# Chunk body: re-spacing of the expert stages across the job list, expert work issued before TensorE waits, half of the clipped-error chain moved to GpSimd, and a merged output projection

A Trainium2 kernel in raw Bass, reviewed for correctness before it was run.

## The reference

~~~python
import numpy as np
import jax
import jax.numpy as jnp
def _softmax(x, axis=-1):
    return jax.nn.softmax(x, axis=axis)
def _gelu(x):
    return jax.nn.gelu(x, approximate=True)
def _silu(x):
    return jax.nn.silu(x)
def _sigmoid(x):
    return jax.nn.sigmoid(x)
def _layernorm(x, axis=-1, eps=1e-05):
    m = jnp.mean(x, axis=axis, keepdims=True)
    v = jnp.var(x, axis=axis, keepdims=True)
    return (x - m) / jnp.sqrt(v + eps)
def _scatter_add(tgt, idx, src, axis=0):
    return tgt.at[idx].add(src)
def _segment_sum(src, seg, n):
    return jax.ops.segment_sum(src, seg, n)
kernel_name = 'mk_sandwich_d1_jaxref_r4_667b44'
def setup_inputs(seed: int=0):
    np.random.seed(seed)
    _w = jnp.asarray
    def _L0_attn_setup():
        import jax, jax.numpy as jnp
        import numpy as np
        B, T, DM, H, DH = (4, 512, 256, 16, 64)
        DI = H * DH
        CLIP = 1.0
        LN_EPS = 1e-05
        key = jax.random.key(seed)
        ks = jax.random.split(key, 9)
        def xav(k, shape):
            lim = float(np.sqrt(6.0 / (shape[0] + shape[1])))
            return jax.random.uniform(k, shape, jnp.float32, -lim, lim)
        def kai(k, shape):
            lim = float(1.0 / np.sqrt(shape[1]))
            return jax.random.uniform(k, shape, jnp.float32, -lim, lim)
        return {'x': jax.random.normal(ks[0], (B, T, DM), jnp.float32), 'Wq': xav(ks[1], (DI, DM)), 'Wk': xav(ks[2], (DI, DM)), 'Wv': xav(ks[3], (DI, DM)), 'Wa': kai(ks[4], (DI, DM)), 'ba': jnp.full((DI,), 3.0, jnp.float32), 'Wb': kai(ks[5], (H, DM)), 'bb': jnp.zeros((H,), jnp.float32), 'Wg': kai(ks[6], (H, DM)), 'bg': jnp.zeros((H,), jnp.float32), 'WaR': kai(ks[7], (DI, DM)), 'baR': jnp.full((DI,), 3.0, jnp.float32), 'Wo': xav(ks[8], (DM, DI)), 'ln_w': jnp.ones((DM,), jnp.float32), 'ln_b': jnp.zeros((DM,), jnp.float32)}
    _L0_attn_in = _L0_attn_setup()
    def _L0_ffn_setup():
        import jax, jax.numpy as jnp
        import numpy as np
        H = 256
        I = 128
        E = 64
        G = 8
        TOPK_GROUP = 4
        K = 8
        I_SH = 256
        SCALE = 2.5
        def _route(x, router_w, e_bias):
            T = x.shape[0]
            scores = jax.nn.sigmoid(x.astype(jnp.float32) @ router_w.T.astype(jnp.float32))
            sfc = jax.lax.stop_gradient(scores) + e_bias[None, :]
            group_scores = jax.lax.top_k(sfc.reshape(T, G, E // G), 2)[0].sum(-1)
            _, gidx = jax.lax.top_k(group_scores, TOPK_GROUP)
            gmask = jax.nn.one_hot(gidx, G, dtype=sfc.dtype).sum(1)
            smask = jnp.repeat(gmask, E // G, axis=1)
            masked = jnp.where(smask > 0, sfc, 0.0)
            _, topk_idx = jax.lax.top_k(masked, K)
            w = jnp.take_along_axis(scores, topk_idx, axis=1)
            w = w / (w.sum(-1, keepdims=True) + 1e-20)
            return (topk_idx, w * SCALE)
        key = jax.random.key(seed)
        ks = jax.random.split(key, 9)
        s = 0.02
        return {'hidden_states': jax.random.normal(ks[0], (2, 256, H), jnp.float32), 'router_w': jax.random.normal(ks[1], (E, H), jnp.float32) * s, 'e_bias': jnp.zeros((E,), jnp.float32), 'Wg': jax.random.normal(ks[2], (E, H, I), jnp.float32) * s, 'Wu': jax.random.normal(ks[3], (E, H, I), jnp.float32) * s, 'Wd': jax.random.normal(ks[4], (E, I, H), jnp.float32) * s, 'SWg': jax.random.normal(ks[5], (H, I_SH), jnp.float32) * s, 'SWu': jax.random.normal(ks[6], (H, I_SH), jnp.float32) * s, 'SWd': jax.random.normal(ks[7], (I_SH, H), jnp.float32) * s}
    _L0_ffn_in = _L0_ffn_setup()
    _d = {'L0_attn_x': _L0_attn_in['x'], 'L0_attn_Wq': _L0_attn_in['Wq'], 'L0_attn_Wk': _L0_attn_in['Wk'], 'L0_attn_Wv': _L0_attn_in['Wv'], 'L0_attn_Wa': _L0_attn_in['Wa'], 'L0_attn_ba': _L0_attn_in['ba'], 'L0_attn_Wb': _L0_attn_in['Wb'], 'L0_attn_bb': _L0_attn_in['bb'], 'L0_attn_Wg': _L0_attn_in['Wg'], 'L0_attn_bg': _L0_attn_in['bg'], 'L0_attn_WaR': _L0_attn_in['WaR'], 'L0_attn_baR': _L0_attn_in['baR'], 'L0_attn_Wo': _L0_attn_in['Wo'], 'L0_attn_ln_w': _L0_attn_in['ln_w'], 'L0_attn_ln_b': _L0_attn_in['ln_b'], 'L0_ffn_router_w': _L0_ffn_in['router_w'], 'L0_ffn_e_bias': _L0_ffn_in['e_bias'], 'L0_ffn_Wg': _L0_ffn_in['Wg'], 'L0_ffn_Wu': _L0_ffn_in['Wu'], 'L0_ffn_Wd': _L0_ffn_in['Wd'], 'L0_ffn_SWg': _L0_ffn_in['SWg'], 'L0_ffn_SWu': _L0_ffn_in['SWu'], 'L0_ffn_SWd': _L0_ffn_in['SWd']}
    _x0 = _d['L0_attn_x']
    _d['L0_attn_x'] = jax.random.normal(jax.random.fold_in(jax.random.key(seed), 1), (2, 2048, 256), dtype=_x0.dtype)
    del _x0
    return _d
def reference(L0_attn_x, L0_attn_Wq, L0_attn_Wk, L0_attn_Wv, L0_attn_Wa, L0_attn_ba, L0_attn_Wb, L0_attn_bb, L0_attn_Wg, L0_attn_bg, L0_attn_WaR, L0_attn_baR, L0_attn_Wo, L0_attn_ln_w, L0_attn_ln_b, L0_ffn_router_w, L0_ffn_e_bias, L0_ffn_Wg, L0_ffn_Wu, L0_ffn_Wd, L0_ffn_SWg, L0_ffn_SWu, L0_ffn_SWd):
    def _L0_attn_ref(x, Wq, Wk, Wv, Wa, ba, Wb, bb, Wg, bg, WaR, baR, Wo, ln_w, ln_b):
        import jax, jax.numpy as jnp
        import numpy as np
        B, T, DM, H, DH = (4, 512, 256, 16, 64)
        DI = H * DH
        CLIP = 1.0
        LN_EPS = 1e-05
        Bs, Ts, _ = x.shape
        residual = x
        mu = jnp.mean(x, -1, keepdims=True)
        var = jnp.mean((x - mu) ** 2, -1, keepdims=True)
        xn = (x - mu) / jnp.sqrt(var + LN_EPS) * ln_w + ln_b
        q = (xn @ Wq.T).reshape(Bs, Ts, H, DH)
        k = (xn @ Wk.T).reshape(Bs, Ts, H, DH)
        v = (xn @ Wv.T).reshape(Bs, Ts, H, DH)
        alpha = jax.nn.sigmoid(xn @ Wa.T + ba).reshape(Bs, Ts, H, DH)
        aR = jax.nn.sigmoid(xn @ WaR.T + baR).reshape(Bs, Ts, H, DH)
        beta = jax.nn.sigmoid(xn @ Wb.T + bb)
        gamma = jax.nn.sigmoid(xn @ Wg.T + bg)
        tm = lambda a: jnp.moveaxis(a, 1, 0)
        xs = (tm(q), tm(k), tm(v), tm(alpha), tm(aR), tm(beta), tm(gamma))
        S0 = jnp.zeros((Bs, H, DH, DH), x.dtype)
        def step(carry, inp):
            S, R = carry
            q_t, k_t, v_t, a_t, aR_t, b_t, g_t = inp
            kn = k_t / jnp.maximum(jnp.linalg.norm(k_t, axis=-1, keepdims=True), 1e-12)
            pred = jnp.einsum('bhji,bhj->bhi', S, kn)
            r = jnp.clip(v_t - pred, -CLIP, CLIP)
            S = a_t[..., None] * S
            kp = jnp.einsum('bhd,bhde->bhe', kn, S)
            S = S + b_t[..., None, None] * kn[..., None] * (v_t - kp)[..., None, :]
            o = jnp.einsum('bhji,bhj->bhi', S, q_t)
            R = aR_t[..., None] * R
            kpR = jnp.einsum('bhd,bhde->bhe', kn, R)
            R = R + g_t[..., None, None] * kn[..., None] * (r - kpR)[..., None, :]
            o = o + jnp.einsum('bhji,bhj->bhi', R, q_t)
            return ((S, R), o)
        _, os = jax.lax.scan(step, (S0, S0), xs)
        out = jnp.moveaxis(os, 0, 1).reshape(Bs, Ts, DI) @ Wo.T
        return out + residual
    def _L0_ffn_ref(hidden_states, router_w, e_bias, Wg, Wu, Wd, SWg, SWu, SWd):
        import jax, jax.numpy as jnp
        import numpy as np
        H = 256
        I = 128
        E = 64
        G = 8
        TOPK_GROUP = 4
        K = 8
        I_SH = 256
        SCALE = 2.5
        def _route(x, router_w, e_bias):
            T = x.shape[0]
            scores = jax.nn.sigmoid(x.astype(jnp.float32) @ router_w.T.astype(jnp.float32))
            sfc = jax.lax.stop_gradient(scores) + e_bias[None, :]
            group_scores = jax.lax.top_k(sfc.reshape(T, G, E // G), 2)[0].sum(-1)
            _, gidx = jax.lax.top_k(group_scores, TOPK_GROUP)
            gmask = jax.nn.one_hot(gidx, G, dtype=sfc.dtype).sum(1)
            smask = jnp.repeat(gmask, E // G, axis=1)
            masked = jnp.where(smask > 0, sfc, 0.0)
            _, topk_idx = jax.lax.top_k(masked, K)
            w = jnp.take_along_axis(scores, topk_idx, axis=1)
            w = w / (w.sum(-1, keepdims=True) + 1e-20)
            return (topk_idx, w * SCALE)
        orig_shape = hidden_states.shape
        x = hidden_states.reshape(-1, orig_shape[-1])
        T = x.shape[0]
        topk_idx, topk_w = _route(x, router_w, e_bias)
        coef = jnp.zeros((T, E), topk_w.dtype).at[jnp.arange(T)[:, None], topk_idx].add(topk_w)
        g = jnp.einsum('th,ehi->tei', x, Wg)
        u = jnp.einsum('th,ehi->tei', x, Wu)
        h = jax.nn.silu(g) * u * coef[:, :, None]
        moe_out = jnp.einsum('tei,eih->th', h, Wd)
        shared = jax.nn.silu(x @ SWg) * (x @ SWu) @ SWd
        return (moe_out + shared).reshape(orig_shape)
    x = L0_attn_x
    x = x + _layernorm(_L0_attn_ref(_layernorm(x, axis=-1), L0_attn_Wq, L0_attn_Wk, L0_attn_Wv, L0_attn_Wa, L0_attn_ba, L0_attn_Wb, L0_attn_bb, L0_attn_Wg, L0_attn_bg, L0_attn_WaR, L0_attn_baR, L0_attn_Wo, L0_attn_ln_w, L0_attn_ln_b), axis=-1)
    x = x + _layernorm(_L0_ffn_ref(_layernorm(x, axis=-1), L0_ffn_router_w, L0_ffn_e_bias, L0_ffn_Wg, L0_ffn_Wu, L0_ffn_Wd, L0_ffn_SWg, L0_ffn_SWu, L0_ffn_SWd), axis=-1)
    return x
_drawn_inputs = setup_inputs
def setup_inputs(seed=0):
    import zlib
    import numpy as np
    out = dict(_drawn_inputs(seed))
    spreads = {'L0_attn_ba': (3.0, 0.2),
     'L0_attn_bb': (0.0, 0.1),
     'L0_attn_bg': (0.0, 0.1),
     'L0_attn_baR': (3.0, 0.2),
     'L0_attn_ln_w': (1.0, 0.2),
     'L0_attn_ln_b': (0.0, 0.1),
     'L0_ffn_e_bias': (0.0, 0.1)}
    factors = {}
    for name, (base, spread) in spreads.items():
        noise = np.random.default_rng([zlib.crc32(name.encode()), seed]).standard_normal(out[name].shape)
        drawn = base * np.exp(spread * noise) if base else spread * noise
        out[name] = jnp.asarray(drawn.astype(out[name].dtype))
    for name, factor in factors.items():
        out[name] = (out[name] * factor).astype(out[name].dtype)
    return out
~~~

## The kernel before

This version passed the check below.

Parts that the change does not touch are left out, as marked.

~~~python
from contextlib import ExitStack
import concourse.bass as bass
from concourse import mybir
ALU = mybir.AluOpType
ACT = mybir.ActivationFunctionType
F32 = mybir.dt.float32
AX_X = mybir.AxisListType.X
P = 128
C = 64
NB = 3
Q = 32
LEVELS = 4
EPS = 1e-5
K_TINY = 1e-24
STREAMS = [(0, 0), (1, 0), (0, 1), (1, 1)]
E = 64
G = 8
SCALE = 2.5
BIG = 3.0e38
RUN = 22
GROUPS = [range(0, 16), range(16, 32), range(32, 49), range(49, 66)]
SMALL = {"V": "act", "KT": "act", "A": "dve", "PQ": "dve", "RQ": "dve", "Y": "dve", "N": "act", "Z": "act", "X": "act",
         "KS": "dve", "KR": "dve", "U": "act", "PR": "dve", "W": "act", "O": "act", "SU": "dve", "RU": "dve",
         "OUT": "dve"}
WIDE = {"SB": "dve", "RT": "act", "RL": "act", "XT": "act", "a": "dve", "r": "dve", "k": "act", "q": "act"}
def order_of_jobs(chunk, front):
    if not chunk:
        return [("RT", ""), ("RL", "")]
    jobs = [("SB", ""), ("V", "0"), ("V", "1")] + [("KT", f"{g}{h}") for g in range(2) for h in range(2)]
    jobs += [("A", f"{g}{h}") for g, h in STREAMS] + [("RT", "")] + [("PQ", str(i)) for i in range(4)]
    jobs += [("RL", ""), ("RQ", "0"), ("RQ", "1")] + [("XT", "")] * front
    for l in range(1, LEVELS + 1):
        for g in range(2):
            jobs += [("Y", f"{l}{g}")] + [("arkq"[l - 1], str(g))] * front
        jobs += [("N", f"{l}{g}") for g in range(2)]
    for kind in ("Z", "X", "KS", "KR", "U", "PR", "W", "O", "SU", "RU"):
        jobs += [(kind, "0"), (kind, "1")]
    return jobs + [("OUT", "")]
class Order:
    def __init__(self, chunk, front, experts):
        jobs = order_of_jobs(chunk, front)
        self.experts = experts
        self.base = [i * (len(jobs) - 4) // max(len(experts), 1) for i in range(len(experts))]
        self.end = len(jobs) + 3
        self.place = {kind + i: n for n, (kind, i) in enumerate(jobs)}
        self.engine, self.emptied, self.done, self.before = {}, {}, {}, {}
        for table, banks in ((SMALL, NB), (WIDE, 1)):
            mine = [(kind, kind + i) for kind, i in jobs if kind in table]
            for n, (kind, name) in enumerate(mine):
                self.engine[name] = table[kind]
                self.done[name] = n + 1
                self.before[name] = mine[n - banks][1] if n >= banks else None
                self.emptied[name] = sum(table[k] == table[kind] for k, _ in mine[:n + 1])
class Tensors:
    pass
def semaphores(nc, ctx, names):
    sems = {n: ctx.enter_context(nc.semaphore(n)) for n in names}
    return sems, [sems[n] for n in names]
def alloc_attention(nc, ctx):
    t = Tensors()
    def sb(name, shape):
        return ctx.enter_context(nc.sbuf_tensor(name, shape, F32))
    t.wq, t.wk, t.wa, t.war = (sb(n, [P, 2, 1024]) for n in ("wq", "wk", "wa", "war"))
    t.wv = sb("wv", [P, 2, 2, 512])
    t.wo = sb("wo", [P, 8, 256])
    t.wbg = sb("wbg", [P, 2, 2, 16])
    t.gate_bias = sb("gate_bias", [P, 2, 8])
# ... lines 68 to 75 left out
    t.restart = ctx.enter_context(nc.sbuf_tensor("restart", [P, 1024], mybir.dt.bfloat16))
# ... lines 77 to 95 left out
    t.bg = sb("bg", [P, 2, 16])
    t.bn, t.nbn2 = sb("bn", [P, 2, 16]), sb("nbn2", [P, 2, 16])
    t.L = [sb("L_s", [P, 16, C]), sb("L_r", [P, 16, C])]
    t.T = [sb("T_s", [P, 16, Q]), sb("T_r", [P, 16, Q])]
# ... lines 100 to 105 left out
    t.B, t.U = t.L
    t.BR = sb("BR", [P, 16, C])
    t.rw, t.e_bias = sb("rw", [P, 2, E]), sb("e_bias", [P, E])
    t.xf, t.xfs = sb("xf", [P, 256]), sb("xfs", [P, 2, P])
    t.xfT_new, t.xfT = sb("xfT_new", [P, 2, 5, P]), sb("xfT", [P, 2, 4, P])
    t.coef_new, t.coef = sb("coef_new", [P, 5, E]), sb("coef", [P, 4, E + 2])
    t.acc = sb("acc", [P, 4, 256])
    t.wg, t.wu, t.wd = sb("wg", [P, 2, 2, P]), sb("wu", [P, 2, 2, P]), sb("wd", [P, 2, 256])
    t.coef_run = sb("coef_run", [P, 4, RUN])
    t.h = sb("h", [P, 512])
    t.score, t.sfc, t.work = sb("score", [P, E]), sb("sfc", [P, E]), sb("work", [P, E])
    t.top = sb("top", [P, G, 8])
    t.gsum, t.gtop, t.grep, t.gmask = (sb(n, [P, 8]) for n in ("gsum", "gtop", "group_rep", "gmask"))
    t.wsum = sb("wsum", [P, 2])
    t.fin_stats, t.fin_mv, t.fin_tmp = sb("fin_stats", [P, 4, 6]), sb("fin_mv", [P, 4, 2]), sb("fin_tmp", [P, 6, 4])
    t.ps = [ctx.enter_context(nc.psum_tensor(f"bank{i}", [P, 512], F32)) for i in range(8)]
    names = ["consts_loaded", "x_loaded", "x_res_loaded",
             "mm_done", "front_mm", "dve_emptied", "act_emptied", "front_dve", "front_act",
             "dve_link", "act_link", "ln_var_ready", "ln_guess_ready", "xhat_ready", "x2_made", "dec_end_ready",
             "res_copied", "norm_sq_ready", "norm_guess_ready", "bg_z_ready", "bg_exp_ready",
             "scales_ready", "coef_ready", "L_ready", "T0_ready", "restart_ready", "N0_ready",
             "T_ready", "inv_ready", "bv_ready", "B_ready", "BR_ready",
             "scan_done", "log_ready", "dec_ready", "plus_made", "states_ready", "pool_link", "xf_ready",
             "x2_stored", "x2_loaded", "xfT_kept", "block_ready", "g_done", "u_done", "sig_ready", "h_ready",
             "y_done", "y_added", "weights_loaded", "next_loaded", "fin_var", "fin_guess", "fin_rows", "fin_added",
             "out_stored"]
    t.sem, t.sems = semaphores(nc, ctx, names)
    return t
def wait_emptied(eng, t, o, name):
    wide = name.rstrip("01234") in WIDE
    eng.wait_ge(t.sem["front_" + o.engine[name] if wide else o.engine[name] + "_emptied"], o.emptied[name])
def slot_of(ap, dim, slot):
    if isinstance(slot, int):
        return ap[:, slot] if dim == 1 else ap[:, :, slot]
    if dim == 1:
        return ap[:, bass.ds(slot, 1), :].rearrange("p o n -> p (o n)")
    return ap[:, :, bass.ds(slot, 1), :].rearrange("p k o n -> p k (o n)")
def bc(ap, n):
    p, u = ap.shape
    return ap.rearrange("p (u o) -> p u o", o=1).broadcast_to([p, u, n])
def over(ap, u):
    p, n = ap.shape
    return ap.rearrange("p (o n) -> p o n", o=1).broadcast_to([p, u, n])
def blk(ap):
    return ap.rearrange("p (u n) -> p u n", n=C)
def load_expert(sp, a, wg, wu, wd, e, slot, sem):
    for w, src in ((wg, a["wg"]), (wu, a["wu"])):
        v = src.rearrange("e (k p) i -> e p k i", p=P)
        v = v[e] if isinstance(e, int) else v[bass.ds(e, 1)].rearrange("o p k i -> (o p) k i")
        sp.dma_start(w[:, slot, :, :], v).then_inc(sem, 16)
    v = a["wd"][e] if isinstance(e, int) else a["wd"][bass.ds(e, 1)].rearrange("o p d -> (o p) d")
    sp.dma_start(wd[:, slot, :], v).then_inc(sem, 16)
class ExpertsOnTensor:
    def __init__(self, nc, pe, t, o, first):
        self.nc, self.pe, self.t, self.o, self.first = nc, pe, t, o, first
        self.place = 0
    def through(self, place):
        while self.place <= place:
            for i, base in enumerate(self.o.base):
# ... lines 165 to 198 left out
class ExpertsOnScalar:
    def __init__(self, nc, act, t, o, link):
        self.nc, self.act, self.t, self.o, self.link = nc, act, t, o, link
        self.place = 0
    def through(self, place):
        while self.place <= place:
            for i, base in enumerate(self.o.base):
# ... lines 206 to 213 left out
class ExpertsOnVector:
    def __init__(self, nc, dve, t, o, link):
        self.nc, self.dve, self.t, self.o, self.link = nc, dve, t, o, link
        self.place = 0
    def through(self, place):
        while self.place <= place:
            for i, base in enumerate(self.o.base):
# ... lines 221 to 233 left out
    def add(self, i):
        e = self.o.experts[i]
        for m in range(4):
# ... lines 237 to 246 left out
            if m % 2 == 1:
                ins.then_inc(self.t.sem["y_added"], 1)
def block_in_place(nc, pool, t):
    nc.gpsimd.tensor_copy(t.xfT[:], t.xfT_new[:, :, 1:5, :])
    nc.gpsimd.tensor_copy(t.coef[:, :, 0:E], t.coef_new[:, 1:5, :]).then_inc(t.sem["block_ready"], 1)
    pool.wait_ge(t.sem["block_ready"], 1)
def route_scores(nc, t, link):
    link(nc.vector.tensor_scalar(t.score[:], t.score[:], 1.0, None, ALU.add))
# ... lines 255 to 276 left out
def body(nc, t, a, n, X, scratch, slot, front, experts=(), first=False, prefetch=None):
    o = Order(True, front, experts)
    with nc.Block() as block:
# ... lines 280 to 283 left out
        def _(sp):
# ... lines 285 to 301 left out
            if experts:
                sp.wait_ge(t.sem["weights_loaded"], 48 * (len(experts) - 1))
            if prefetch is not None:
                sp.wait_ge(t.sem["y_done"], 2 * (len(experts) - 1))
                load_expert(sp, a, t.wg, t.wu, t.wd, prefetch, prefetch % 2, t.sem["next_loaded"])
                sp.wait_ge(t.sem["next_loaded"], 48)
        @block.tensor
        def _(pe):
# ... lines 310 to 367 left out
            for i in range(4):
                ps = begin(f"PQ{i}")
                for m in range(4):
                    u = 4 * i + m
                    for j in range(2):
                        r = slice(C * j, C * j + C)
                        mm = nc.tensor.matmul(ps[r, 2 * C * m:2 * C * m + 2 * C], t.kminus[0][r, u, :],
                                              t.pq[r, :, u, :], start=True, stop=True)
                mm.then_inc(t.sem["mm_done"], 1)
            ps = begin("RL")
            for kt in range(2):
                mm = nc.tensor.matmul(ps[:, 0:E], t.xfs[:, kt, :], t.rw[:, kt, :], start=(kt == 0), stop=(kt == 1))
            mm.then_inc(t.sem["front_mm"], 1)
            for h in range(2):
                units(f"RQ{h}", h, [(of(t.kminus[1]), of(t.rqplus))])
            if front:
                ps = begin("XT")
                pe.wait_ge(t.sem["xhat_ready"], 1)
                for kt in range(2):
                    mm = nc.tensor.transpose(ps[:, P * kt:P * kt + P], t.xhat[:, P * kt:P * kt + P], t.ident[:, :])
                mm.then_inc(t.sem["front_mm"], 1)
            def blocks(name, lhsT, rhs):
                ps = begin(name)
                for u in range(16):
                    for q in range(4):
                        r = slice(Q * q, Q * q + Q)
                        mm = nc.tensor.matmul(ps[r, Q * u:Q * u + Q], lhsT(r, q, u), rhs[r, u, :], start=True, stop=True)
                mm.then_inc(t.sem["mm_done"], 1)
            for l in range(1, LEVELS + 1):
                if front:
                    if l == 1:
                        wait_emptied(pe, t, o, "XT")
                    name, w = [("a", t.wa), ("r", t.war), ("k", t.wk), ("q", t.wq)][l - 1]
                for g in range(2):
                    if l == 1:
                        pe.wait_ge(t.sem["N0_ready"], g + 1)
                    else:
                        wait_emptied(pe, t, o, f"N{l - 1}{g}")
                    blocks(f"Y{l}{g}", lambda r, q, u: t.L[g][r, u, Q * (q % 2):Q * (q % 2) + Q], t.N[g])
                    if front:
                        projection(f"{name}{g}", w, g)
                for g in range(2):
                    wait_emptied(pe, t, o, f"Y{l}{g}")
                    if l > 1:
                        pe.wait_ge(t.sem["T_ready"], 2 * (l - 2) + g + 1)
                    blocks(f"N{l}{g}", lambda r, q, u: t.T[g][r, u, :], t.Y[g])
            for g in range(2):
                wait_emptied(pe, t, o, f"N{LEVELS}{g}")
                ps = begin(f"Z{g}")
                for u in range(16):
                    for j in range(2):
                        top, low = slice(C * j, C * j + Q), slice(C * j + Q, C * j + C)
                        mm = nc.tensor.matmul(ps[top, Q * u:Q * u + Q], t.L[g][low, u, 0:Q], t.N[g][low, u, :],
                                              start=True, stop=True)
                mm.then_inc(t.sem["mm_done"], 1)
            for g in range(2):
                wait_emptied(pe, t, o, f"Z{g}")
                pe.wait_ge(t.sem["T_ready"], 2 * (LEVELS - 1) + g + 1)
                ps = begin(f"X{g}")
                for u in range(16):
                    for j in range(2):
                        top = slice(C * j, C * j + Q)
                        mm = nc.tensor.matmul(ps[top, Q * u:Q * u + Q], t.T[g][top, u, :], t.Y[g][top, u, :],
                                              start=True, stop=True)
                mm.then_inc(t.sem["mm_done"], 1)
            for h in range(2):
                units(f"KS{h}", h, [(of(t.kplus[0]), of(t.S))])
            for h in range(2):
                units(f"KR{h}", h, [(of(t.kplus[1]), of(t.R))])
            for h in range(2):
                pe.wait_ge(t.sem["B_ready"], h + 1)
                wait_emptied(pe, t, o, "X0")
                pe.wait_ge(t.sem["inv_ready"], 1)
                units(f"U{h}", h, [(of(t.inv[0]), of(t.B))])
            for h in range(2):
                wait_emptied(pe, t, o, f"U{h}")
                units(f"PR{h}", h, [(lambda r, u: t.pq[r, 0, u, :], of(t.S)),
                                    (lambda r, u: t.pqT[r, u, 0, :], of(t.U))])
            for h in range(2):
                pe.wait_ge(t.sem["BR_ready"], h + 1)
                wait_emptied(pe, t, o, "X1")
                pe.wait_ge(t.sem["inv_ready"], 2)
                units(f"W{h}", h, [(of(t.inv[1]), of(t.BR))])
            for h in range(2):
                wait_emptied(pe, t, o, f"W{h}")
                units(f"O{h}", h, [(of(t.S), lambda r, u: t.pq[r, 1, u, :]),
                                   (of(t.U), lambda r, u: t.pqT[r, u, 1, :]),
                                   (of(t.R), of(t.rqplus)),
                                   (of(t.B), of(t.rqT))])
            for h in range(2):
                units(f"SU{h}", h, [(of(t.kT[0]), of(t.U))])
            for h in range(2):
                units(f"RU{h}", h, [(of(t.kT[1]), of(t.B))])
            ps = begin("OUT")
            for h in range(2):
                wait_emptied(pe, t, o, f"O{h}")
            for hp in range(8):
                for b in range(2):
                    mm = nc.tensor.matmul(ps[C * b:C * b + C, 0:256], t.V[:, 2 * hp + b, :], t.wo[:, hp, :],
                                          start=(hp == 0), stop=(hp == 7))
            mm.then_inc(t.sem["mm_done"], 1)
            moe.through(o.end)
        @block.vector
        def _(dve):
            links = [0]
            def link(ins):
                links[0] += 1
                ins.then_inc(t.sem["dve_link"], 1)
                dve.wait_ge(t.sem["dve_link"], links[0])
            moe = ExpertsOnVector(nc, dve, t, o, link)
            def mm(name):
                moe.through(o.place[name])
                dve.wait_ge(t.sem["front_mm" if name.rstrip("01234") in WIDE else "mm_done"], o.done[name])
                return bank(name)
            def ln_stats(i, src):
                link(nc.vector.bn_stats(t.stats[:, i, :], src))
                link(nc.vector.bn_aggr(t.mv[:, i, :], t.stats[:, i, :]))
                nc.vector.tensor_scalar(t.ln_tmp[:, i, 0:1], t.mv[:, i, 1:2], EPS, None,
                                        ALU.add).then_inc(t.sem["ln_var_ready"], 1)
            def ln_apply(i, order, dst, src):
# ... lines 488 to 493 left out
                return nc.vector.tensor_scalar(dst, src, t.mv[:, i, 0:1], t.ln_tmp[:, i, 5:6],
                                               ALU.subtract, ALU.mult)
            nc.vector.tensor_copy(t.dec_end[:], t.dec[:, :, :, C - 1]).then_inc(t.sem["dec_end_ready"], 1)
            ps = mm("SB")
            nc.vector.tensor_scalar(t.sc[:, 0, :], ps[:, 0:16], K_TINY, None, ALU.max).then_inc(t.sem["norm_sq_ready"], 1)
            nc.vector.tensor_tensor(t.bgz[:], ps[:, 16:48].rearrange("p (g u) -> p g u", g=2), t.bg_bias[:],
                                    ALU.add).then_inc(t.sem["front_dve"], 1)
# ... lines 501 to 521 left out
            for s, (g, h) in enumerate(STREAMS):
                ps = mm(f"A{g}{h}")
                dve.wait_ge(t.sem["coef_ready"], s + 1)
                nc.vector.tensor_tensor(t.L[g][:, half[h], :], blk(ps[:, :]), t.L[g][:, half[h], :],
                                        ALU.mult).then_inc(t.sem["dve_emptied"], 1)
                if s == 0:
                    ln_apply(3, 2, t.xf[:, :], t.y[:, :]).then_inc(t.sem["xf_ready"], 1)
# ... lines 529 to 534 left out
            for i in range(4):
                ps = mm(f"PQ{i}")
                nc.vector.tensor_tensor(t.pqT[:, 4 * i:4 * i + 4, :, :].rearrange("p u g n -> p u (g n)"),
                                        ps[:, :].rearrange("p (u n) -> p u n", n=2 * C),
                                        over(t.pq_mask[:].rearrange("p g n -> p (g n)"), 4),
                                        ALU.mult).then_inc(t.sem["dve_emptied"], 1)
            for h in range(2):
                ps = mm(f"RQ{h}")
                nc.vector.tensor_tensor(t.rqT[:, half[h], :], blk(ps[:, :]), over(t.pq_mask[:, 1, :], 8),
                                        ALU.mult).then_inc(t.sem["dve_emptied"], 1)
            def add_gate_bias(gate, i):
                ps = mm(f"{'ar'[gate]}{i}")
                nc.vector.tensor_tensor(
                    t.z[:, gate, 512 * i:512 * i + 512].rearrange("p (m n) -> p m n", n=P),
                    ps[:, :].rearrange("p (m n) -> p m n", n=P),
                    bc(t.gate_bias[:, gate, 4 * i:4 * i + 4], P), ALU.add).then_inc(t.sem["front_dve"], 1)
            def running_sum(gate):
                dve.wait_ge(t.sem["log_ready"], gate + 1)
# ... lines 553 to 557 left out
            for l in range(1, LEVELS + 1):
                for g in range(2):
                    ps = mm(f"Y{l}{g}")
                    nc.vector.tensor_tensor(t.Y[g][:], ps[:, :].rearrange("p (u n) -> p u n", n=Q),
                                            over(t.merge_mask[:, l - 1, :], 16), ALU.mult).then_inc(t.sem["dve_emptied"], 1)
                    if front and l <= 2:
                        add_gate_bias(l - 1, g)
                for g in range(2):
                    moe.through(o.place[f"N{l}{g}"])
                    wait_emptied(dve, t, o, f"N{l}{g}")
                    nc.vector.transpose(t.T[g][:], t.N[g][:]).then_inc(t.sem["T_ready"], 1)
                if l == 1:
                    wait_emptied(dve, t, o, "RL")
# ... lines 571 to 573 left out
                if l == 3:
                    if first:
                        dve.wait_ge(t.sem["block_ready"], 1)
                    route_best(nc, t, link, slot)
                if front and l >= 3:
                    running_sum(l - 3)
            for h in range(2):
                ps = mm(f"KS{h}")
                link(nc.vector.tensor_tensor(t.B[:, half[h], :], blk(ps[:, :]), bc(t.nbn2[:, 0, half[h]], C),
                                             ALU.mult))
                dve.wait_ge(t.sem["bv_ready"], 1)
                nc.vector.tensor_tensor(t.B[:, half[h], :], t.B[:, half[h], :], t.bv[:, half[h], :],
                                        ALU.add).then_inc(t.sem["B_ready"], 1)
                dve.wait_ge(t.sem["B_ready"], h + 1)
                dve.sem_inc(t.sem["dve_emptied"], 1)
            for h in range(2):
                ps = mm(f"KR{h}")
                nc.vector.tensor_tensor(t.BR[:, half[h], :], blk(ps[:, :]), bc(t.nbn2[:, 1, half[h]], C),
                                        ALU.mult).then_inc(t.sem["dve_emptied"], 1)
            for h in range(2):
                ps = mm(f"PR{h}")
                r = t.bv[:, half[h], :]
                nc.vector.tensor_tensor(r, blk(ps[:, :]), bc(t.sc[:, 6, half[h]], C), ALU.mult).then_inc(t.sem["dve_emptied"], 1)
                wait_emptied(dve, t, o, f"PR{h}")
                link(nc.vector.tensor_tensor(r, t.V[:, half[h], :], r, ALU.subtract))
                link(nc.vector.tensor_scalar(r, r, -1.0, 1.0, ALU.max, ALU.min))
                link(nc.vector.tensor_tensor(r, r, bc(t.bn[:, 1, half[h]], C), ALU.mult))
                nc.vector.tensor_tensor(t.BR[:, half[h], :], t.BR[:, half[h], :], r, ALU.add).then_inc(t.sem["BR_ready"], 1)
            for g, state in enumerate((t.S, t.R)):
                for h in range(2):
                    ps = mm(f"{'SR'[g]}U{h}")
                    nc.vector.tensor_tensor(state[:, half[h], :], blk(ps[:, :]), state[:, half[h], :],
                                            ALU.add).then_inc(t.sem["dve_emptied"], 1)
                    wait_emptied(dve, t, o, f"{'SR'[g]}U{h}")
                    nc.vector.tensor_tensor(state[:, half[h], :], state[:, half[h], :],
                                            bc(t.dec_end[:, g, half[h]], C), ALU.mult).then_inc(t.sem["states_ready"], 1)
            ps = mm("OUT")
            dve.wait_ge(t.sem["res_copied"], 1)
            dve.wait_ge(t.sem["x2_stored"], 16)
            nc.vector.tensor_tensor(t.y[:], ps[:, 0:256], t.res[:], ALU.add).then_inc(t.sem["dve_emptied"], 1)
            moe.through(o.end)
        @block.scalar
        def _(act):
            links = [0]
            def link(ins):
                links[0] += 1
                ins.then_inc(t.sem["act_link"], 1)
                act.wait_ge(t.sem["act_link"], links[0])
            moe = ExpertsOnScalar(nc, act, t, o, link)
            def mm(name):
                moe.through(o.place[name])
                act.wait_ge(t.sem["front_mm" if name.rstrip("01234") in WIDE else "mm_done"], o.done[name])
                return bank(name)
            def empty(name, dst):
                ps = mm(name)
                nc.scalar.copy(dst, blk(ps[:, :])).then_inc(t.sem["act_emptied"], 1)
            def ln_guess(i, order):
                act.wait_ge(t.sem["ln_var_ready"], order)
# ... lines 632 to 634 left out
            act.wait_ge(t.sem["norm_sq_ready"], 1)
            link(nc.scalar.activation(t.sc[:, 1, :], t.sc[:, 0, :], ACT.Ln))
            nc.scalar.activation(t.sc[:, 2, :], t.sc[:, 1, :], ACT.Exp, scale=-0.5).then_inc(t.sem["norm_guess_ready"], 1)
            wait_emptied(act, t, o, "SB")
            nc.scalar.activation(t.bgz[:], t.bgz[:], ACT.Exp, scale=-1.0).then_inc(t.sem["bg_exp_ready"], 1)
            ln_guess(2, 1)
            for h in range(2):
                empty(f"V{h}", t.V[:, half[h], :])
            ln_guess(3, 2)
            for g in range(2):
                for h in range(2):
                    empty(f"KT{g}{h}", t.kT[g][:, half[h], :])
            if front:
                ln_guess(0, 3)
# ... lines 649 to 670 left out
            def front_copy(name, dst):
                ps = mm(name)
                nc.scalar.copy(dst, blk(ps[:, :])).then_inc(t.sem["front_act"], 1)
            for l in range(1, LEVELS + 1):
                if front and l >= 3:
                    name, dst = (("k", t.k), ("q", t.q))[l - 3]
                    front_copy(f"{name}0", dst[:, half[0], :])
                    front_copy(f"{name}1", dst[:, half[1], :])
                for g in range(2):
                    ps = mm(f"N{l}{g}")
                    nc.scalar.copy(t.N[g][:], ps[:, :].rearrange("p (u n) -> p u n", n=Q)).then_inc(t.sem["act_emptied"], 1)
                if front and l in (1, 2):
                    exp_gate(l - 1)
                if front and l == 3:
                    decays(0)
            for k, dst, off in (("Z", t.Y, 0), ("X", t.inv, Q)):
                for g in range(2):
                    ps = mm(f"{k}{g}")
                    for j in range(2):
                        r = slice(C * j, C * j + Q)
                        ins = nc.scalar.copy(dst[g][r, :, off:off + Q],
                                             ps[r, :].rearrange("p (u n) -> p u n", n=Q))
                    ins.then_inc(t.sem["act_emptied"], 1)
                if front and k == "Z":
                    decays(1)
            for h in range(2):
                empty(f"U{h}", t.U[:, half[h], :])
            for h in range(2):
                empty(f"W{h}", t.B[:, half[h], :])
            for h in range(2):
                empty(f"O{h}", t.V[:, half[h], :])
            moe.through(o.end)
        @block.gpsimd
        def _(pool):
            nc.gpsimd.tensor_copy(t.res[:], t.res_new[:]).then_inc(t.sem["res_copied"], 1)
            if first:
                block_in_place(nc, pool, t)
            pool.wait_ge(t.sem["scales_ready"], 1)
            for g, h in STREAMS:
                nc.gpsimd.tensor_tensor(t.L[g][:, half[h], :], bc(t.nbn2[:, g, half[h]], C), over(t.strict[:], 8),
                                        ALU.mult).then_inc(t.sem["coef_ready"], 1)
            wait_emptied(pool, t, o, "V1")
            nc.gpsimd.tensor_tensor(t.bv[:], t.V[:], bc(t.bn[:, 0, :], C), ALU.mult).then_inc(t.sem["bv_ready"], 1)
            for s, (g, h) in enumerate(STREAMS):
                wait_emptied(pool, t, o, f"A{g}{h}")
                nc.gpsimd.tensor_tensor(t.L[g][:, half[h], :], t.L[g][:, half[h], :], over(t.eye[:], 8),
                                        ALU.add).then_inc(t.sem["L_ready"], 1)
            pool.wait_ge(t.sem["L_ready"], 4)
            for g in range(2):
                for q in range(4):
                    r = slice(Q * q, Q * q + Q)
                    ins = nc.gpsimd.tensor_tensor(t.T[g][r, :, :], t.L[g][r, :, Q * (q % 2):Q * (q % 2) + Q],
                                                  over(t.pair_mask[r, :], 16), ALU.mult)
                ins.then_inc(t.sem["T0_ready"], 1)
            pool.wait_ge(t.sem["T0_ready"], 2)
            wait_emptied(pool, t, o, "RT")
            nc.gpsimd.tensor_copy(slot_of(t.xfT_new, 2, slot), t.xfs[:]).then_inc(t.sem["xfT_kept"], 1)
            pool.wait_ge(t.sem["xfT_kept"], 1)
            for g in range(2):
                wait_emptied(pool, t, o, f"N{LEVELS}{g}")
                for q in range(4):
                    r = slice(Q * q, Q * q + Q)
                    ins = nc.gpsimd.tensor_copy(t.inv[g][r, :, Q * (q % 2):Q * (q % 2) + Q], t.N[g][r, :, :])
                ins.then_inc(t.sem["inv_ready"], 1)
            pool.wait_ge(t.sem["inv_ready"], 2)
            if front:
                def product(last_use, dst, a, b):
                    pool.wait_ge(t.sem["mm_done"], o.done[last_use])
                    nc.gpsimd.tensor_tensor(dst, a, b, ALU.mult).then_inc(t.sem["plus_made"], 1)
                wait_emptied(pool, t, o, "k1")
                for g in range(2):
                    pool.wait_ge(t.sem["dec_ready"], g + 1)
                    product("RQ1", t.kminus[g][:], t.k[:], t.c[:, g, :, :])
                product("KS1", t.kplus[0][:], t.k[:], t.dec[:, 0, :, :])
                product("KR1", t.kplus[1][:], t.k[:], t.dec[:, 1, :, :])
                product("PR1", t.pq[:, 0, :, 1:C], t.k[:, :, 1:C], t.dec[:, 0, :, 0:C - 1])
                nc.gpsimd.tensor_copy(t.pq[:, 0, :, 0:1], t.k[:, :, 0:1])
                product("W1", t.BR[:], t.k[:], t.k[:])
                wait_emptied(pool, t, o, "q1")
                product("O1", t.pq[:, 1, :, :], t.q[:], t.dec[:, 0, :, :])
                product("O1", t.rqplus[:], t.q[:], t.dec[:, 1, :, :])
def first_front(nc, t, X, consts):
    with nc.Block() as block:
        half = [slice(8 * h, 8 * h + 8) for h in range(2)]
        @block.sync
        def _(sp):
            for b in range(2):
                sp.dma_start(t.x_new[C * b:C * b + C, :], X(0, b)).then_inc(t.sem["x_loaded"], 16)
            for dst, src in consts:
                sp.dma_start(dst, src).then_inc(t.sem["consts_loaded"], 16)
            sp.wait_ge(t.sem["consts_loaded"], 16 * len(consts))
        @block.gpsimd
        def _(pool):
            nc.gpsimd.memset(t.restart[:], 1.0).then_inc(t.sem["pool_link"], 1)
            pool.wait_ge(t.sem["pool_link"], 1)
            nc.gpsimd.memset(t.restart[:].rearrange("p (u n) -> p u n", n=C)[:, :, 0:1], 0.0).then_inc(
                t.sem["restart_ready"], 1)
# ... lines 768 to 775 left out
            for g in range(2):
                pool.wait_ge(t.sem["dec_ready"], g + 1)
                nc.gpsimd.tensor_tensor(t.kminus[g][:], t.k[:], t.c[:, g, :, :], ALU.mult)
                nc.gpsimd.tensor_tensor(t.kplus[g][:], t.k[:], t.dec[:, g, :, :], ALU.mult)
# ... lines 780 to 785 left out
        def _(dve):
# ... lines 787 to 792 left out
            for i, (src, dst) in enumerate(((t.x_new, t.res_new), (t.res_new, t.xhat))):
# ... lines 794 to 807 left out
                else:
                    ins.then_inc(t.sem["xhat_ready"], 1)
            dve.wait_ge(t.sem["consts_loaded"], 16 * len(consts))
            for gate in range(2):
                for i in range(2):
                    name = f"{'ar'[gate]}{i}"
                    dve.wait_ge(t.sem["front_mm"], 1 + 2 * gate + i + 1)
                    nc.vector.tensor_tensor(
                        t.z[:, gate, 512 * i:512 * i + 512].rearrange("p (m n) -> p m n", n=P),
                        t.ps[2 * gate + i][:, :].rearrange("p (m n) -> p m n", n=P),
                        bc(t.gate_bias[:, gate, 4 * i:4 * i + 4], P), ALU.add).then_inc(t.sem["front_dve"], 1)
            dve.wait_ge(t.sem["restart_ready"], 1)
            for gate in range(2):
# ... lines 821 to 824 left out
        def _(pe):
            pe.wait_ge(t.sem["consts_loaded"], 16 * len(consts))
            pe.wait_ge(t.sem["xhat_ready"], 1)
            for kt in range(2):
# ... lines 829 to 847 left out
        def _(act):
# ... lines 849 to 854 left out
            for i in range(2):
                act.wait_ge(t.sem["ln_var_ready"], i + 1)
                link(nc.scalar.activation(t.ln_tmp[:, i, 1:2], t.ln_tmp[:, i, 0:1], ACT.Ln))
                nc.scalar.activation(t.ln_tmp[:, i, 2:3], t.ln_tmp[:, i, 1:2], ACT.Exp,
                                     scale=-0.5).then_inc(t.sem["ln_guess_ready"], 1)
            act.wait_ge(t.sem["consts_loaded"], 16 * len(consts))
            act.wait_ge(t.sem["front_mm"], 1)
            for kt in range(2):
# ... lines 863 to 879 left out
def last_tile(nc, t, slot, scratch_slot):
    with nc.Block() as block:
# ... lines 882 to 936 left out
        @block.gpsimd
        def _(pool):
            pool.wait_ge(t.sem["front_act"], 1)
            nc.gpsimd.tensor_copy(slot_of(t.xfT_new, 2, slot), t.xfs[:]).then_inc(t.sem["xfT_kept"], 1)
def experts_alone(nc, t, a, first, count):
    g_bank, u_bank, y_bank = (4, 0), (5, 1), (6, 2)
    h = (t.h[:], t.L[0][:, 0:8, :].rearrange("p u n -> p (u n)"))
    with nc.Block() as block:
# ... lines 945 to 954 left out
        @block.gpsimd
        def _(pool):
            src = t.coef[:, :, first:first + count] if isinstance(first, int) else t.coef[:, :, bass.ds(first, count)]
            nc.gpsimd.tensor_copy(t.coef_run[:, :, 0:count], src).then_inc(t.sem["coef_ready"], 1)
# ... lines 959 to 1019 left out
def start_last_block(nc, t):
    with nc.Block() as block:
        @block.gpsimd
        def _(pool):
            block_in_place(nc, pool, t)
        @block.vector
# ... lines 1026 to 1028 left out
def finish_block(nc, t, out, x2_rows, b):
    Ov = out.rearrange("b (n t) d -> b t n d", t=C)
    x2 = t.L[0][:].rearrange("p u n -> p (u n)").rearrange("p (m d) -> p m d", d=256)
    with nc.Block() as block:
        @block.vector
        def _(dve):
# ... lines 1035 to 1053 left out
            for m in range(4):
                nc.vector.tensor_scalar(t.acc[:, m, :], t.acc[:, m, :], t.fin_mv[:, m, 0:1], rstd[:, m:m + 1],
                                        ALU.subtract, ALU.mult).then_inc(t.sem["fin_rows"], 1)
        @block.scalar
        def _(act):
# ... lines 1059 to 1062 left out
        @block.gpsimd
        def _(pool):
            pool.wait_ge(t.sem["x2_loaded"], 16)
            for m in range(4):
                pool.wait_ge(t.sem["fin_rows"], m + 1)
                nc.gpsimd.tensor_tensor(t.acc[:, m, :], t.acc[:, m, :], x2[:, m, :], ALU.add).then_inc(
                    t.sem["fin_added"], 1)
# ... lines 1070 to 1081 left out
def program(nc, a, out):
# ... lines 1083 to 1085 left out
    x2_rows = nc.dram_tensor("x2_rows", (chunks + 1, P, 256), F32, kind="Internal").ap()
    with ExitStack() as ctx:
# ... lines 1088 to 1092 left out
        def X(n, b):
            if isinstance(n, int):
                return Xv[n, b]
            return Xv[bass.ds(n, 1), b].rearrange("o t d -> (o t) d")
        def group_body(n, m, front=True, prefetch=True):
            body(nc, t, a, n, X, scratch, m + 1, front, GROUPS[m], first=(m == 0),
                 prefetch=GROUPS[(m + 1) % 4][0] if prefetch else None)
# ... lines 1100 to 1169 left out
def kernel(**inputs):
# ... lines 1171 to 1176 left out
    for name, arr in layouts(_np, inputs).items():
        arrays[f"in_{name}_dram"] = arr
        aps[name] = nc.dram_tensor(f"in_{name}_dram", arr.shape, _mybir.dt.from_np(arr.dtype), kind="ExternalInput").ap()
    out = nc.dram_tensor("out_0_dram", (2, 2048, 256), _mybir.dt.float32, kind="ExternalOutput").ap()
# ... lines 1181 to 1184 left out
~~~

## The change

The expert stages are spread so that the last expert of a group finishes with the OUT job, which does away with the tail of expert work after the attention chunk. TensorE issues the expert matmuls that are due before it blocks on an attention dependency, so its stalls are filled. The second half of the clipped error moves from VectorE to GpSimd under its own semaphore. The output projection uses one 128-column matmul per head pair instead of two 64-column ones.

~~~diff
--- before.py
+++ after.py
@@ -39,10 +39,10 @@
 class Order:
     def __init__(self, chunk, front, experts):
         jobs = order_of_jobs(chunk, front)
         self.experts = experts
-        self.base = [i * (len(jobs) - 4) // max(len(experts), 1) for i in range(len(experts))]
-        self.end = len(jobs) + 3
+        self.base = [i * (len(jobs) - 4) // (len(experts) - 1) for i in range(len(experts))]
+        self.end = len(jobs) - 1
         self.place = {kind + i: n for n, (kind, i) in enumerate(jobs)}
         self.engine, self.emptied, self.done, self.before = {}, {}, {}, {}
         for table, banks in ((SMALL, NB), (WIDE, 1)):
             mine = [(kind, kind + i) for kind, i in jobs if kind in table]
@@ -123,9 +123,9 @@
              "mm_done", "front_mm", "dve_emptied", "act_emptied", "front_dve", "front_act",
              "dve_link", "act_link", "ln_var_ready", "ln_guess_ready", "xhat_ready", "x2_made", "dec_end_ready",
              "res_copied", "norm_sq_ready", "norm_guess_ready", "bg_z_ready", "bg_exp_ready",
              "scales_ready", "coef_ready", "L_ready", "T0_ready", "restart_ready", "N0_ready",
-             "T_ready", "inv_ready", "bv_ready", "B_ready", "BR_ready",
+             "T_ready", "inv_ready", "bv_ready", "B_ready", "BR0_ready", "BR1_ready",
              "scan_done", "log_ready", "dec_ready", "plus_made", "states_ready", "pool_link", "xf_ready",
              "x2_stored", "x2_loaded", "xfT_kept", "block_ready", "g_done", "u_done", "sig_ready", "h_ready",
              "y_done", "y_added", "weights_loaded", "next_loaded", "fin_var", "fin_guess", "fin_rows", "fin_added",
              "out_stored"]
@@ -395,24 +395,28 @@
                 mm.then_inc(t.sem["mm_done"], 1)
             for l in range(1, LEVELS + 1):
                 if front:
                     if l == 1:
+                        moe.through(o.place["Y10"])
                         wait_emptied(pe, t, o, "XT")
                     name, w = [("a", t.wa), ("r", t.war), ("k", t.wk), ("q", t.wq)][l - 1]
                 for g in range(2):
+                    moe.through(o.place[f"Y{l}{g}"])
                     if l == 1:
                         pe.wait_ge(t.sem["N0_ready"], g + 1)
                     else:
                         wait_emptied(pe, t, o, f"N{l - 1}{g}")
                     blocks(f"Y{l}{g}", lambda r, q, u: t.L[g][r, u, Q * (q % 2):Q * (q % 2) + Q], t.N[g])
                     if front:
                         projection(f"{name}{g}", w, g)
                 for g in range(2):
+                    moe.through(o.place[f"N{l}{g}"])
                     wait_emptied(pe, t, o, f"Y{l}{g}")
                     if l > 1:
                         pe.wait_ge(t.sem["T_ready"], 2 * (l - 2) + g + 1)
                     blocks(f"N{l}{g}", lambda r, q, u: t.T[g][r, u, :], t.Y[g])
             for g in range(2):
+                moe.through(o.place[f"Z{g}"])
                 wait_emptied(pe, t, o, f"N{LEVELS}{g}")
                 ps = begin(f"Z{g}")
                 for u in range(16):
                     for j in range(2):
@@ -420,8 +424,9 @@
                         mm = nc.tensor.matmul(ps[top, Q * u:Q * u + Q], t.L[g][low, u, 0:Q], t.N[g][low, u, :],
                                               start=True, stop=True)
                 mm.then_inc(t.sem["mm_done"], 1)
             for g in range(2):
+                moe.through(o.place[f"X{g}"])
                 wait_emptied(pe, t, o, f"Z{g}")
                 pe.wait_ge(t.sem["T_ready"], 2 * (LEVELS - 1) + g + 1)
                 ps = begin(f"X{g}")
                 for u in range(16):
@@ -434,22 +439,26 @@
                 units(f"KS{h}", h, [(of(t.kplus[0]), of(t.S))])
             for h in range(2):
                 units(f"KR{h}", h, [(of(t.kplus[1]), of(t.R))])
             for h in range(2):
+                moe.through(o.place[f"U{h}"])
                 pe.wait_ge(t.sem["B_ready"], h + 1)
                 wait_emptied(pe, t, o, "X0")
                 pe.wait_ge(t.sem["inv_ready"], 1)
                 units(f"U{h}", h, [(of(t.inv[0]), of(t.B))])
             for h in range(2):
+                moe.through(o.place[f"PR{h}"])
                 wait_emptied(pe, t, o, f"U{h}")
                 units(f"PR{h}", h, [(lambda r, u: t.pq[r, 0, u, :], of(t.S)),
                                     (lambda r, u: t.pqT[r, u, 0, :], of(t.U))])
             for h in range(2):
-                pe.wait_ge(t.sem["BR_ready"], h + 1)
+                moe.through(o.place[f"W{h}"])
+                pe.wait_ge(t.sem["BR0_ready" if h == 0 else "BR1_ready"], 1)
                 wait_emptied(pe, t, o, "X1")
                 pe.wait_ge(t.sem["inv_ready"], 2)
                 units(f"W{h}", h, [(of(t.inv[1]), of(t.BR))])
             for h in range(2):
+                moe.through(o.place[f"O{h}"])
                 wait_emptied(pe, t, o, f"W{h}")
                 units(f"O{h}", h, [(of(t.S), lambda r, u: t.pq[r, 1, u, :]),
                                    (of(t.U), lambda r, u: t.pqT[r, u, 1, :]),
                                    (of(t.R), of(t.rqplus)),
@@ -461,13 +470,11 @@
             ps = begin("OUT")
             for h in range(2):
                 wait_emptied(pe, t, o, f"O{h}")
             for hp in range(8):
-                for b in range(2):
-                    mm = nc.tensor.matmul(ps[C * b:C * b + C, 0:256], t.V[:, 2 * hp + b, :], t.wo[:, hp, :],
-                                          start=(hp == 0), stop=(hp == 7))
+                both = t.V[:, 2 * hp:2 * hp + 2, :].rearrange("p b n -> p (b n)")
+                mm = nc.tensor.matmul(ps[:, 0:256], both, t.wo[:, hp, :], start=(hp == 0), stop=(hp == 7))
             mm.then_inc(t.sem["mm_done"], 1)
-            moe.through(o.end)
         @block.vector
         def _(dve):
             links = [0]
             def link(ins):
@@ -591,15 +598,17 @@
                 nc.vector.tensor_tensor(t.BR[:, half[h], :], blk(ps[:, :]), bc(t.nbn2[:, 1, half[h]], C),
                                         ALU.mult).then_inc(t.sem["dve_emptied"], 1)
             for h in range(2):
                 ps = mm(f"PR{h}")
-                r = t.bv[:, half[h], :]
-                nc.vector.tensor_tensor(r, blk(ps[:, :]), bc(t.sc[:, 6, half[h]], C), ALU.mult).then_inc(t.sem["dve_emptied"], 1)
-                wait_emptied(dve, t, o, f"PR{h}")
-                link(nc.vector.tensor_tensor(r, t.V[:, half[h], :], r, ALU.subtract))
-                link(nc.vector.tensor_scalar(r, r, -1.0, 1.0, ALU.max, ALU.min))
-                link(nc.vector.tensor_tensor(r, r, bc(t.bn[:, 1, half[h]], C), ALU.mult))
-                nc.vector.tensor_tensor(t.BR[:, half[h], :], t.BR[:, half[h], :], r, ALU.add).then_inc(t.sem["BR_ready"], 1)
+                nc.vector.tensor_tensor(t.bv[:, half[h], :], blk(ps[:, :]), bc(t.sc[:, 6, half[h]], C),
+                                        ALU.mult).then_inc(t.sem["dve_emptied"], 1)
+                if h == 0:
+                    wait_emptied(dve, t, o, "PR0")
+                    r, BR0 = t.bv[:, half[0], :], t.BR[:, half[0], :]
+                    link(nc.vector.tensor_tensor(r, t.V[:, half[0], :], r, ALU.subtract))
+                    link(nc.vector.tensor_scalar(r, r, -1.0, 1.0, ALU.max, ALU.min))
+                    link(nc.vector.tensor_tensor(r, r, bc(t.bn[:, 1, half[0]], C), ALU.mult))
+                    nc.vector.tensor_tensor(BR0, BR0, r, ALU.add).then_inc(t.sem["BR0_ready"], 1)
             for g, state in enumerate((t.S, t.R)):
                 for h in range(2):
                     ps = mm(f"{'SR'[g]}U{h}")
                     nc.vector.tensor_tensor(state[:, half[h], :], blk(ps[:, :]), state[:, half[h], :],
@@ -610,9 +619,8 @@
             ps = mm("OUT")
             dve.wait_ge(t.sem["res_copied"], 1)
             dve.wait_ge(t.sem["x2_stored"], 16)
             nc.vector.tensor_tensor(t.y[:], ps[:, 0:256], t.res[:], ALU.add).then_inc(t.sem["dve_emptied"], 1)
-            moe.through(o.end)
         @block.scalar
         def _(act):
             links = [0]
             def link(ins):
@@ -698,9 +706,8 @@
             for h in range(2):
                 empty(f"W{h}", t.B[:, half[h], :])
             for h in range(2):
                 empty(f"O{h}", t.V[:, half[h], :])
-            moe.through(o.end)
         @block.gpsimd
         def _(pool):
             nc.gpsimd.tensor_copy(t.res[:], t.res_new[:]).then_inc(t.sem["res_copied"], 1)
             if first:
@@ -732,8 +739,20 @@
                     r = slice(Q * q, Q * q + Q)
                     ins = nc.gpsimd.tensor_copy(t.inv[g][r, :, Q * (q % 2):Q * (q % 2) + Q], t.N[g][r, :, :])
                 ins.then_inc(t.sem["inv_ready"], 1)
             pool.wait_ge(t.sem["inv_ready"], 2)
+            def clipped_error():
+                wait_emptied(pool, t, o, "PR1")
+                r, BR1 = t.bv[:, half[1], :], t.BR[:, half[1], :]
+                nc.gpsimd.tensor_tensor(r, t.V[:, half[1], :], r, ALU.subtract).then_inc(t.sem["pool_link"], 1)
+                pool.wait_ge(t.sem["pool_link"], 1)
+                nc.gpsimd.tensor_scalar(r, r, -1.0, 1.0, ALU.max, ALU.min).then_inc(t.sem["pool_link"], 1)
+                pool.wait_ge(t.sem["pool_link"], 2)
+                nc.gpsimd.tensor_tensor(r, r, bc(t.bn[:, 1, half[1]], C), ALU.mult).then_inc(t.sem["pool_link"], 1)
+                pool.wait_ge(t.sem["pool_link"], 3)
+                nc.gpsimd.tensor_tensor(BR1, BR1, r, ALU.add).then_inc(t.sem["BR1_ready"], 1)
+            if not front:
+                clipped_error()
             if front:
                 def product(last_use, dst, a, b):
                     pool.wait_ge(t.sem["mm_done"], o.done[last_use])
                     nc.gpsimd.tensor_tensor(dst, a, b, ALU.mult).then_inc(t.sem["plus_made"], 1)
@@ -742,8 +761,9 @@
                     pool.wait_ge(t.sem["dec_ready"], g + 1)
                     product("RQ1", t.kminus[g][:], t.k[:], t.c[:, g, :, :])
                 product("KS1", t.kplus[0][:], t.k[:], t.dec[:, 0, :, :])
                 product("KR1", t.kplus[1][:], t.k[:], t.dec[:, 1, :, :])
+                clipped_error()
                 product("PR1", t.pq[:, 0, :, 1:C], t.k[:, :, 1:C], t.dec[:, 0, :, 0:C - 1])
                 nc.gpsimd.tensor_copy(t.pq[:, 0, :, 0:1], t.k[:, :, 0:1])
                 product("W1", t.BR[:], t.k[:], t.k[:])
                 wait_emptied(pool, t, o, "q1")
~~~

## The check

The check is the build for the chip, then a run in the instruction-level simulator with its race detector on. The run must end, and the outputs must be finite and agree with the reference within bounds. The ways it can end:

A. it passes
B. a data race: two accesses to the same memory (SBUF, PSUM or DRAM) that nothing orders, a PSUM bank conflict among them
C. a semaphore race: a wait that different increments can meet, or an increment or clear that is not ordered with a wait and can change what the wait sees
D. deadlock or hang: instructions wait on each other for ever, whether the build finds the cycle, the simulator stops, or the run times out
E. NaN or inf turns up in an output or on the way
F. wrong values: finite, but they differ from the reference by more than the check allows
G. a read of memory that was never written or still holds another tile's data, or an access out of bounds
H. the build refuses the kernel: no space, an operand or instruction that the hardware rules do not allow, or a check of the builder such as low-precision accumulation
I. the chip stops the program with an error

## The review, before the run

**Expert schedule (riskiest).** With `front`, `order_of_jobs` gives 65 jobs: 20 up to and including XT, 24 in the four levels, 20 in the ten pairs, and OUT. The tail places are O0 58, O1 59, SU0 60, SU1 61, RU0 62, RU1 63, OUT 64.

The old bases for 16 experts ended at 15*61//16 = 57. The new ones, `i * (len(jobs) - 4) // (len(experts) - 1)`, end at 15*61//15 = 61, with 56 before it. For 17 experts they are 57 and 61. Without `front` there are 56 jobs, so the last base is 52 and O1 is at 50. An empty `experts` never evaluates the division.

Each engine issues expert stages only through `through(place)`, and all three closing `moe.through(o.end)` calls are gone.
- VectorE's last job is `mm("OUT")`, which reaches place 64, the new `o.end`.
- TensorE ends with `begin("OUT")`. Its body is hidden, but it presumably calls `through` as `mm` does, so it also reaches 64.
- ScalarE's last job is `empty("O1", ...)`. SU, RU and OUT are all "dve" in `SMALL`. Its last call is therefore `moe.through(o.place["O1"])`, which is 59.

The last expert starts at 61. ScalarE's share of it follows the g matmul and cannot be placed before its base, so ScalarE's program never contains it. The old last base of 57 left room before 59, and `through(o.end)` covered the rest.

Consequences: `sig_ready` stays one expert short. VectorE waits for it when `through` reaches the last expert's h stage, near RU or OUT. TensorE then waits for `h_ready` before the last y matmul. ScalarE reaches the end of its block, and the block never ends. This happens in the first body that has experts. The hidden stage offsets do not rescue it: they would have to be -2 or lower.

**Early `through` on TensorE.** A stage at place p needs VectorE and ScalarE stages of lower or equal places. Those depend on jobs that TensorE has already issued. No new cycle found. Expert spacing grows slightly (3.25 places or more), so bank reuse is no tighter.

**Clipped error on GpSimd.** `wait_emptied(pool, t, o, "PR1")` orders GpSimd after VectorE's write of `bv` half 1. It also covers KR1's write of `BR` half 1, which comes earlier in the same `dve_emptied` count. The three dependent steps are separated by `pool_link` waits of 1, 2 and 3. `pool_link` has no other use in the body, and absolute counts restart per block as for the other semaphores. Safe.

**V reuse.** ScalarE overwrites `V` half 1 at O1. That follows W1, which waits for `BR1_ready`, and GpSimd read `V` before that. Safe.

**GpSimd order.** `clipped_error()` follows the KR1 product and precedes the PR1 product. The earlier waits (`k1`, `dec_ready`, RQ1, KS1, KR1) are all met before W1, so this path closes no cycle. `product("W1", t.BR...)` writes BR only after W1 is done.

**BR semaphores.** Each of `BR0_ready` and `BR1_ready` gets one increment and one wait of 1. No increment from another engine can satisfy either wait.

**Merged OUT matmul.** `V[:, 2hp:2hp+2, :]` flattens to 128 contiguous columns. Output partition 64b+n matches the old slices. One accumulation group of eight covers a [128, 256] fp32 output inside one bank. Safe.

**Numerics and operands.** The GpSimd chain does the same arithmetic on SBUF only and touches no PSUM. No new uninitialised read was found.

The place that deserves the least trust is the end of the ScalarE block, after the O copies, against the new last base.

Chances: A 5%, B 2%, C 1%, D 87%, E 1%, F 2%, G 1%, H 1%, I 0%.

Forecast: D.

## The result

The version deadlocked.

~~~text
DeadlockException: Deadlock detected!
simulate(): machine quiescent with 6 timeline(s) still parked — deadlock:
  core 0 I-5088: parked on SemWait { wait: SyncWait { sync_type: semaphore, id: 147, ant_name: Some("h_ready"), wait_mode: sem_ge_imm, wait_value: Some(16), wait_reg: None }, receive_overhead_ns: 12 }
  core 0 I-5548: parked on SemWait { wait: SyncWait { sync_type: semaphore, id: 146, ant_name: Some("sig_ready"), wait_mode: sem_ge_imm, wait_value: Some(16), wait_reg: None }, receive_overhead_ns: 7 }
  core 0 I-5550: parked on DeviceAcquire { device: Engine { engine: DVE, component: WAIT_STAGE }, role: OTHER, parts: DeviceParts { mask: 65535, mode: 0 } }
  core 0 I-5843: parked on SemWait { wait: SyncWait { sync_type: semaphore, id: 97, ant_name: Some("barrier_Pool_Activation_PE_DVE_SP_release"), wait_mode: sem_ge_imm, wait_value: Some(1), wait_reg: None }, receive_overhead_ns: 4 }
  core 0 I-5849: parked on SemWait { wait: SyncWait { sync_type: semaphore, id: 97, ant_name: Some("barrier_Pool_Activation_PE_DVE_SP_release"), wait_mode: sem_ge_imm, wait_value: Some(1), wait_reg: None }, receive_overhead_ns: 0 }
  core 0 I-5851: parked on SemWait { wait: SyncWait { sync_type: semaphore, id: 96, ant_name: Some("barrier_Pool_Activation_PE_DVE_SP_gather"), wait_mode: sem_ge_imm, wait_value: Some(4), wait_reg: None }, receive_overhead_ns: 8 }
  Core 0: PL waits for SP, SP waits for PL.
  The program has branches, so an instruction said to be still to come may never run.
  Core 0: PL is stuck at I-5851 (EventSemaphore, just before kernel.py:1100): barrier_Pool_Activation_PE_DVE_SP_gather (Sem96) is 2 and must be >= 4. SP I-5848 (Drain, just after kernel.py:157) adds 1 on each pass of its loop, and SP is stuck in that loop at I-5849; 111 more instructions would add to it.
  Core 0: SP is stuck at I-5849 (EventSemaphore, just after kernel.py:157): barrier_Pool_Activation_PE_DVE_SP_release (Sem97) is 0 and must be >= 1. PL I-5852 (EventSemaphore, just before kernel.py:1100) would add 4, but comes 1 instruction after I-5851, where PL is stuck; 27 more instructions would add to it.
  Core 0: DVE is stuck at I-5548 (TensorTensor, kernel.py:230): sig_ready (Sem146) is 15 and must be >= 16. ACT I-5583 (Activation, kernel.py:213) adds 1 on each pass of its loop, and ACT is stuck in that loop at I-5843; 146 more instructions would add to it.
[cut]
~~~

## The repair

A later version passed the same check. Against the failing version:

~~~diff
--- before.py
+++ after.py
@@ -701,18 +701,19 @@
                     ins.then_inc(t.sem["act_emptied"], 1)
                 if front and k == "Z":
                     decays(1)
             for h in range(2):
                 empty(f"U{h}", t.U[:, half[h], :])
             for h in range(2):
                 empty(f"W{h}", t.B[:, half[h], :])
             for h in range(2):
                 empty(f"O{h}", t.V[:, half[h], :])
+            moe.through(o.end)
         @block.gpsimd
         def _(pool):
             nc.gpsimd.tensor_copy(t.res[:], t.res_new[:]).then_inc(t.sem["res_copied"], 1)
             if first:
                 block_in_place(nc, pool, t)
             pool.wait_ge(t.sem["scales_ready"], 1)
             for g, h in STREAMS:
                 nc.gpsimd.tensor_tensor(t.L[g][:, half[h], :], bc(t.nbn2[:, g, half[h]], C), over(t.strict[:], 8),
                                         ALU.mult).then_inc(t.sem["coef_ready"], 1)
~~~

## Why

**The fault.** Two edits meet. The base formula becomes `i * (len(jobs) - 4) // (len(experts) - 1)`, and the closing `moe.through(o.end)` is removed from the TensorE, VectorE and ScalarE blocks. After that, an engine issues expert stages only as far as the place of its own last job.

With `front` there are 65 jobs, so O1 is at place 59 and OUT at 64. For 16 experts the last base was 15*61//16 = 57 and is now 15*61//15 = 61. VectorE's last job is OUT, so `mm("OUT")` takes its expert work to place 64. ScalarE's last job is O1, because SU, RU and OUT are all "dve" in `SMALL`. Its last call is therefore `through(59)`. The expert with base 61 never gets its sigmoid stage in the ScalarE program.

**How the message comes about.** The 16 in the waits equals the size of `GROUPS[0]`, `range(0, 16)`. `sig_ready` stands at 15, which fits ScalarE having issued the stage for 15 experts (bases 0 to 56).

In ScalarE's program, an instruction that increments `sig_ready` (I-5583, kernel.py:213) comes before the block-end barrier I-5843. The missing 16th increment would have belonged between the O copies and that barrier. ScalarE is already parked at I-5843 on the barrier release. The next increments by the "146 more instructions" and by I-5583 lie behind that barrier.

In VectorE's program, the wait I-5548 (kernel.py:230, in `ExpertsOnVector`) comes before VectorE's own arrival at the barrier. So VectorE waits for an increment that ScalarE will not issue, and ScalarE waits for a barrier that VectorE cannot reach.

I-5088 waits for `h_ready` to reach 16. It is presumably TensorE, waiting for the last expert's product from VectorE. The gather count of 2 out of 4 fits ScalarE and SP having arrived and TensorE and VectorE not. The tool's "PL waits for SP, SP waits for PL" is only the two ends of that barrier.

**The repair.** One line returns: `moe.through(o.end)` after ScalarE's O copies. It makes ScalarE issue stages up to place 64, the last expert's included, before the block ends. This supplies the missing producer and loosens no wait, so it is a cure.

The repaired version keeps the new bases and `self.end = len(jobs) - 1`. It also leaves the closing call out of the TensorE and VectorE blocks. Those two removals are harmless, since VectorE's job list ends at place 64; TensorE's `begin("OUT")` body is left out, but the passing run agrees.

The GpSimd clipped error, the `BR0_ready`/`BR1_ready` split, the merged OUT matmul and the early `through` calls on TensorE are unchanged in the passing version. They have nothing to do with the hang.

**Not settled.** The offset of ScalarE's stage from its base is in left-out lines. If the 15 increments are experts 0 to 14, the one with base 56 was reached by place 59, so the offset is at most 3. The old last base of 57 would then put the stage at 60 or earlier. Whether removing the ScalarE call alone, with the old bases, would have hung is therefore open (not run). The exact VectorE job at which I-5548 was issued is not shown either.

## On a chip

Yes. The increment is absent from ScalarE's instruction stream, so VectorE would wait for ever on a chip too, and the run would end in an execution timeout. This rests on the code and on the Trainium skill's "Debugging Trainium Hangs", which gives an unsatisfiable set of semaphore waits as a cause of kernel hangs.

## The review in hindsight

The review was right in cause and letter. The deciding step was to stop treating `through` as common to all engines and ask for each engine's last call: "Its last call is therefore `moe.through(o.place["O1"])`, which is 59", set against "The last expert starts at 61". It took the engine of every tail job from `SMALL` and computed the places by counting jobs.

Its prediction that "`sig_ready` stays one expert short" matches the 15 against 16. Its remark that ScalarE "reaches the end of its block" matches I-5843, and the wait for `h_ready` appears too.

Among the things out of sight that it relied on was the offset of ScalarE's stage. It closed that by a bound: the offset would have to be -2 or lower to save the code. It also correctly found the VectorE removal harmless and marked the TensorE one as resting on a hidden `begin`; the repair leaves both removed. No real flaw shows.

## What to carry to other kernels

When work is issued as a side effect of an engine's own jobs, check for each engine that its last such call reaches the last piece of work. A final flush that is redundant on one engine may be the only issuer on another. After moving schedule positions, compare the last position with each engine's own last job, not with the end of the whole list. In a deadlock report, a counter one short whose producer already sits at the closing barrier points to an increment that was never issued.
